# A change to a kernel

A Trainium2 kernel in Tile for eight cores. Each change is traced through the code before it is run; then its result is given, and at the end why.

## The inputs

From the reference program:

~~~python
kernel_name = 'mk_macaron_d2_jaxref_r4_cdb059'
~~~

The reference program's inputs, by name, type and shape, before any split over the cores:

~~~text
L0_attn_emb: bfloat16 [8, 512, 256]
L0_attn_W1: bfloat16 [256, 256]
L0_attn_W2: bfloat16 [256, 256]
L0_attn_W3: bfloat16 [256, 256]
L0_attn_Wo: bfloat16 [256, 256]
L0_ffn_gate_w: bfloat16 [2, 256]
L0_ffn_w1: bfloat16 [2, 256, 1024]
L0_ffn_b1: bfloat16 [2, 1024]
L0_ffn_w2: bfloat16 [2, 1024, 256]
L0_ffn_b2: bfloat16 [2, 256]
L0_ffn_sw1: bfloat16 [256, 1024]
L0_ffn_sb1: bfloat16 [1024]
L0_ffn_sw2: bfloat16 [1024, 256]
L0_ffn_sb2: bfloat16 [256]
L1_attn_Wq: bfloat16 [256, 1024]
L1_attn_Wk: bfloat16 [256, 256]
L1_attn_Wv: bfloat16 [256, 256]
L1_attn_Wo: bfloat16 [1024, 256]
L1_ffn_w_gate: bfloat16 [704, 256]
L1_ffn_w_up: bfloat16 [704, 256]
L1_ffn_w_down: bfloat16 [256, 704]
~~~

## The kernel

This version passes the check below.

~~~python
import math
import numpy as np
import ml_dtypes
import concourse.bass as bass
import concourse.tile as tile
from concourse import mybir
BF = mybir.dt.bfloat16
F32 = mybir.dt.float32
U16 = mybir.dt.uint16
U32 = mybir.dt.uint32
I32 = mybir.dt.int32
ALU = mybir.AluOpType
ACTF = mybir.ActivationFunctionType
AX = mybir.AxisListType
ALL = ("core_a", "core_b", "hbm")
def input_shard_spec():
    return {
        "L0_attn_emb": (ALL, None, None),
        "L1_ffn_w_down": (ALL, None),
    }
def _consts():
    ident = np.eye(128, dtype=np.float32)
    r0 = np.zeros((128, 128), np.float32)
    for i in range(0, 128, 2):
        r0[i + 1, i] = -1.0
        r0[i, i + 1] = 1.0
    r1 = np.zeros((128, 128), np.float32)
    for h in range(0, 128, 64):
        for i in range(32):
            r1[h + i + 32, h + i] = -1.0
            r1[h + i, h + i + 32] = 1.0
    mats = np.concatenate([ident, r0, r1], axis=1).astype(ml_dtypes.bfloat16)
    inv0 = (1.0 / 10000.0 ** (np.arange(0, 32, 2, dtype=np.float32) / np.float32(32))).astype(np.float32)
    t0 = (np.arange(64)[None, :] * 8 + np.arange(8)[:, None]).astype(np.float32)
    f0 = np.repeat(inv0, 2)[:, None, None] * t0[None]
    f0 = np.tile(f0.reshape(32, 512), (4, 1)).astype(np.float32)
    inv1 = (1.0 / 10000.0 ** (np.arange(0, 64, 2, dtype=np.float32) / np.float32(64))).astype(np.float32)
    f1 = np.concatenate([inv1, inv1])[:, None] * np.arange(512, dtype=np.float32)[None]
    f1 = np.tile(f1, (2, 1)).astype(np.float32)
    tabs = np.concatenate([np.cos(f0), np.sin(f0), np.cos(f1), np.sin(f1)], axis=1).astype(ml_dtypes.bfloat16)
    return mats, tabs
class K:
    pass
def kernel(tc: tile.TileContext, ins: dict, outs: list) -> None:
    nc = tc.nc
    from contextlib import ExitStack
    with ExitStack() as ctx:
        _build(ctx, tc, nc, ins, outs)
def _build(ctx, tc, nc, ins, outs):
    P = 128
    out = outs[0]
    cst = ctx.enter_context(tc.tile_pool(name="cst", bufs=1))
    wk = ctx.enter_context(tc.tile_pool(name="wk", bufs=2))
    sm = ctx.enter_context(tc.tile_pool(name="sm", bufs=4))
    ps = ctx.enter_context(tc.psum_pool(name="ps", bufs=1))
    phase = {"first": True}
    SLOTS = {
        "hp": (0, 1, 3),
        "ac": (3, 1, 1),
        "sb": (4, 1, 4),
        "hq": (0, 1, 3),
        "ad": (3, 1, 1),
        "se": (0, 2, 1),
        "st": (0, 2, 2),
        "fc": (0, 1, 2),
        "fd": (2, 1, 2),
        "sf": (0, 1, 2),
        "pr": (2, 1, 2),
        "acc": (4, 1, 2),
        "fa": (4, 1, 2),
        "fb": (6, 1, 2),
    }
    def bank(tag, shape=(512,), dtype=F32):
        b, _, n = SLOTS[tag]
        return ps.tile([P, *shape], dtype, name=tag, tag=tag, bufs=n, offset=b * 2048)
    def acc(tag="acc"):
        return bank("sb" if phase["first"] else tag)
    def trp(cols, tag="acc"):
        return bank("sb" if phase["first"] else tag, (cols * 2 // 2,), BF)
    mats_np, tabs_np = _consts()
    mats_d = nc.inline_tensor(mats_np, name="c_mats")
    tabs_d = nc.inline_tensor(tabs_np, name="c_tabs")
    pid = nc.sync.partition_id()
    blk = tc.block(schedule_with_timeline_sim=True)
    blk.__enter__()
    xb16 = cst.tile([P, 4, 256], BF, name="xb16")
    xv = ins["L0_attn_emb"][0, :, :].rearrange("(t p) e -> p t e", p=P)
    nc.sync.dma_start(xb16[:, 0:2, :], xv[:, 0:2, :])
    gw = cst.tile([P, 2, 256], BF, name="gw")
    nc.scalar.dma_start(gw[:], ins["L0_ffn_gate_w"][:, :].partition_broadcast(P))
    mats = cst.tile([P, 384], BF, name="mats")
    nc.scalar.dma_start(mats[:], mats_d[:, :])
    ident = mats[:, 0:128]
    nc.sync.dma_start(xb16[:, 2:4, :], xv[:, 2:4, :])
    bias_r = cst.tile([24, 128], BF, name="bias_r")
    nc.scalar.dma_start(bias_r[0:16, :], ins["L0_ffn_b1"][:, :].rearrange("e (j p) -> (e j) p", p=P))
    nc.scalar.dma_start(bias_r[16:24, :], ins["L0_ffn_sb1"][:].rearrange("(j p) -> j p", p=P))
    b2r = cst.tile([3, 256], BF, name="b2r")
    nc.scalar.dma_start(b2r[0:2, :], ins["L0_ffn_b2"][:, :])
    nc.scalar.dma_start(b2r[2:3, :], ins["L0_ffn_sb2"][:].rearrange("(o n) -> o n", o=1))
    w1 = []
    w2 = []
    for e in range(3):
        a = cst.tile([P, 2, 1024], BF, name=f"w1_{e}")
        b = cst.tile([P, 8, 256], BF, name=f"w2_{e}")
        src1 = ins["L0_ffn_sw1"][:, :] if e == 2 else ins["L0_ffn_w1"][e, :, :]
        src2 = ins["L0_ffn_sw2"][:, :] if e == 2 else ins["L0_ffn_w2"][e, :, :]
        w1.append((a, src1))
        w2.append((b, src2))
    for e in (2, 0, 1):
        nc.sync.dma_start(w1[e][0][:], w1[e][1].rearrange("(k p) n -> p k n", p=P))
        nc.sync.dma_start(w2[e][0][:], w2[e][1].rearrange("(j p) n -> p j n", p=P))
    w1 = [a for a, _ in w1]
    w2 = [a for a, _ in w2]
    gu_raw = cst.tile([88, 2, 256], BF, name="gu_raw")
    for i, nm in enumerate(("L1_ffn_w_gate", "L1_ffn_w_up")):
        v = ins[nm][:, :].rearrange("(b j) k -> j b k", j=16)
        for jj in range(2):
            nc.sync.dma_start(
                gu_raw[jj * 44 : (jj + 1) * 44, i, :], v[bass.ds(pid * 2 + jj, 1), :, :].rearrange("o b k -> (o b) k")
            )
    dn_raw = cst.tile([32, 704], BF, name="dn_raw")
    nc.sync.dma_start(dn_raw[:], ins["L1_ffn_w_down"][:, :])
    tabs = cst.tile([P, 4, 512], BF, name="tabs")
    nc.sync.dma_start(tabs[:], tabs_d[:, :].rearrange("p (a f) -> p a f", a=4))
    wa_raw = cst.tile([P, 4, 2, 256], BF, name="wa_raw", tag="every", bufs=2)
    for i, nm in enumerate(("L0_attn_W1", "L0_attn_W2", "L0_attn_W3", "L0_attn_Wo")):
        nc.sync.dma_start(wa_raw[:, i, :, :], ins[nm][:, :].rearrange("(m p) e -> p m e", p=P))
    wq_raw = cst.tile([P, 2, 1024], BF, name="wq_raw", tag="every", bufs=2)
    nc.sync.dma_start(wq_raw[:], ins["L1_attn_Wq"][:, :].rearrange("(k p) n -> p k n", p=P))
    wkv = cst.tile([P, 2, 2, 256], BF, name="wkv")
    nc.sync.dma_start(wkv[:, :, 0, :], ins["L1_attn_Wk"][:, :].rearrange("(k p) n -> p k n", p=P))
    nc.sync.dma_start(wkv[:, :, 1, :], ins["L1_attn_Wv"][:, :].rearrange("(k p) n -> p k n", p=P))
    wo1 = cst.tile([P, 8, 256], BF, name="wo1")
    nc.sync.dma_start(wo1[:], ins["L1_attn_Wo"][:, :].rearrange("(c p) n -> p c n", p=P))
    X = [cst.tile([P, 256], F32, name=f"X{t}") for t in range(4)]
    mhalf = cst.tile([P, 2], F32, name="mhalf")
    nc.gpsimd.memset(mhalf[:], -0.5)
    ones = cst.tile([P, 128], BF, name="ones")
    nc.vector.memset(ones[:], 1.0)
    gd = cst.tile([P, 256], F32, name="gd")
    nc.vector.tensor_sub(gd[:], gw[:, 1, :], gw[:, 0, :])
    bt = trp(32)
    nc.tensor.transpose(bt[:, 0:24], bias_r[:], ident[0:24, 0:24])
    bias = cst.tile([P, 24], F32, name="bias")
    nc.vector.tensor_copy(bias[:], bt[:, 0:24])
    wq = cst.tile([P, 2, 1024], BF, name="wq")
    wo_pm = cst.tile([P, 2, 256], BF, name="wo_pm")
    def ln_stats(src):
        st = sm.tile([P, 6], F32, name="st")
        nc.vector.bn_stats(st[:], src)
        mv = sm.tile([P, 2], F32, name="mv")
        nc.vector.bn_aggr(mv[:], st[:])
        ve = sm.tile([P, 1], F32, name="ve")
        nc.gpsimd.tensor_scalar(ve[:], mv[:, 1:2], 1e-5, None, ALU.add)
        rs = sm.tile([P, 1], F32, name="rs")
        nc.gpsimd.tensor_tensor(rs[:], ve[:], mhalf[:, 0:1], ALU.pow)
        return mv, rs
    def normed(src, dst, mv, rs, act=False):
        if act:
            nb = sm.tile([P, 1], F32, name="nb")
            nc.vector.scalar_tensor_tensor(nb[:], mv[:, 0:1], -1.0, rs[:], ALU.mult, ALU.mult)
            nc.scalar.activation(dst, src, ACTF.Identity, bias=nb[:], scale=rs[:])
            return
        nc.vector.tensor_scalar(dst, src, mv[:, 0:1], rs[:], ALU.subtract, ALU.mult)
    flip = [0]
    def evac(dst, src):
        flip[0] ^= 1
        if flip[0]:
            nc.vector.tensor_copy(dst, src)
        else:
            nc.scalar.copy(dst, src)
    den = cst.tile([P, 96], F32, name="den")
    flags = cst.tile([P, 8, 2], BF, name="flags")
    def guard_send():
        lo = sm.tile([P, 96], F32, name="lo", bufs=1)
        nc.vector.tensor_scalar(lo[:], den[:], 1e-30, None, ALU.is_gt)
        ok = sm.tile([P, 96], BF, name="okb", bufs=1)
        nc.vector.scalar_tensor_tensor(ok[:], den[:], 1e30, lo[:], ALU.is_lt, ALU.mult)
        okm = sm.tile([P, 1], F32, name="okm", bufs=1)
        nc.vector.tensor_reduce(okm[:], ok[:], axis=AX.X, op=ALU.min)
        bad = sm.tile([P, 2], BF, name="bad", bufs=1)
        nc.vector.tensor_scalar(bad[:], okm[:].to_broadcast([P, 2]), -1.0, 1.0, ALU.mult, ALU.add)
        a = acc()
        nc.tensor.matmul(a[:, 0:2], lhsT=ones[:], rhs=bad[:], start=True, stop=True)
        fl = sm.tile([P, 2], BF, name="fl", bufs=1)
        nc.vector.tensor_copy(fl[:], a[:, 0:2])
        with tc.collective(replica_groups=[list(range(8))], shared_outs=[flags[:]], sems=1) as cc:
            (recv,) = cc.sems
            inc = cc.remote_dma_broadcast_einops(flags[:], fl[:], remote_sem=recv, repeat="R p f -> S p R f")
            cc.wait_inc(recv, inc, acquire=[flags[:]])
    def guard_value():
        m = sm.tile([1, 1], I32, name="anybad", bufs=1)
        nc.vector.tensor_reduce(m[:], flags[0:1, :, :], axis=AX.XY, op=ALU.max)
        return nc.values_load(m[0:1, 0:1], min_val=0, max_val=128)
    def true_max_exp(dst, lhsT, rhs, scale):
        sp = acc("sb" if phase["first"] else "sf")
        w = 512 // len(rhs)
        for i, r in enumerate(rhs):
            nc.tensor.matmul(sp[:, w * i : w * i + w], lhsT=lhsT, rhs=r, start=True, stop=True)
        mx = sm.tile([P, 1], F32, name="mx")
        nc.vector.tensor_reduce(mx[:], sp[:], axis=AX.X, op=ALU.max)
        nm = sm.tile([P, 1], F32, name="nm")
        nc.vector.tensor_scalar(nm[:], mx[:], -scale, None, ALU.mult)
        e = wk.tile([P, 512], BF, name="esafe", tag="A")
        nc.scalar.activation(e[:], sp[:], ACTF.Exp, bias=nm[:], scale=scale)
        tp = trp(512)
        for kt in range(4):
            nc.tensor.transpose(tp[:, kt * 128 : (kt + 1) * 128], e[:, kt * 128 : (kt + 1) * 128], ident)
        nc.scalar.copy(dst, tp[:].rearrange("p (k q) -> p k q", k=4))
    def ffn0_prep(tiles, hold, first):
        nt = len(tiles)
        xTs = wk.tile([P, 2, nt * 128], BF, name=f"xTs{nt}")
        xTe = wk.tile([P, 2, 2, nt * 128], BF, name=f"xTe{nt}")
        hold.append((xTe, xTs))
        src = [xb16[:, t, :] if first else X[t][:] for t in tiles]
        lns = [ln_stats(s) for s in src]
        yield "D", 0.45 * nt, 1.1
        xns = []
        for q in range(nt):
            mv, rs = lns[q]
            xn = wk.tile([P, 3, 256], BF, name="xn3", bufs=3)
            normed(src[q], xn[:, 2, :], mv, rs)
            xns.append(xn)
            tp = trp(256, "hq")
            for k in range(2):
                nc.tensor.transpose(tp[:, k * 128 : (k + 1) * 128], xn[:, 2, k * 128 : (k + 1) * 128], ident)
            nc.scalar.copy(xTs[:, :, q * 128 : (q + 1) * 128], tp[:].rearrange("p (k t) -> p k t", k=2))
            yield "D", 0.35, 0.1
        for q in range(nt):
            mv, rs = lns[q]
            xn = xns[q]
            junk = wk.tile([P, 256], F32, name="junk", bufs=1)
            g = sm.tile([P, 1], F32, name="g")
            nc.vector.scalar_tensor_tensor(
                junk[:], src[q], mv[:, 0:1], gd[:], ALU.subtract, ALU.mult, accum_out=g[:]
            )
            m1 = sm.tile([P, 1], F32, name="m1")
            nc.vector.tensor_scalar(m1[:], g[:], 0.0, None, ALU.is_gt)
            nc.vector.tensor_scalar(xn[:, 1, :], xn[:, 2, :], m1[:], None, ALU.mult)
            nc.vector.tensor_sub(xn[:, 0, :], xn[:, 2, :], xn[:, 1, :])
            yield "D", 0.9, 0.2
            tp = trp(512, "hq")
            for e in range(2):
                for k in range(2):
                    nc.tensor.transpose(
                        tp[:, (e * 2 + k) * 128 : (e * 2 + k + 1) * 128], xn[:, e, k * 128 : (k + 1) * 128], ident
                    )
            nc.vector.tensor_copy(
                xTe[:, :, :, q * 128 : (q + 1) * 128], tp[:].rearrange("p (e k t) -> p e k t", e=2, k=2)
            )
            yield "D", 0.35, 0.1
    def ffn0_main(tiles, hold, first, dve):
        xTe, xTs = hold[0]
        nt = len(tiles)
        ac = bank("ac" if phase["first"] else "ad")
        nc.tensor.matmul(
            ac[:, 0 : nt * 256],
            lhsT=ones[0:3, :],
            rhs=b2r[:, :].unsqueeze(1).to_broadcast([3, nt, 256]),
            start=True,
            stop=False,
        )
        todo = []
        def second(item):
            n, e, j, hT = item
            for q in range(nt):
                nc.tensor.matmul(
                    ac[:, q * 256 : (q + 1) * 256],
                    lhsT=hT[:, q * 128 : (q + 1) * 128],
                    rhs=w2[e][:, j, :],
                    start=False,
                    stop=(n == 23 and q == nt - 1),
                )
        w = nt * 128
        for n in range(24):
            e, j = (2, 0, 1)[n // 8], n % 8
            hp = bank("hp" if phase["first"] else "hq")
            for k in range(2):
                nc.tensor.matmul(
                    hp[:, 0:w],
                    lhsT=w1[e][:, k, j * 128 : (j + 1) * 128],
                    rhs=xTs[:, k, :] if e == 2 else xTe[:, e, k, :],
                    start=(k == 0),
                    stop=(k == 1),
                )
            hT = wk.tile([P, w], BF, name=f"hT{nt}", bufs=6)
            bc = bias[:, e * 8 + j : e * 8 + j + 1]
            if n % dve != dve - 1:
                nc.scalar.activation(hT[:], hp[:, 0:w], ACTF.Relu, bias=bc)
            else:
                nc.vector.tensor_scalar(hT[:], hp[:, 0:w], bc, 0.0, ALU.add, ALU.max)
            todo.append((n, e, j, hT))
            if len(todo) > (3 if nt == 2 else 5):
                second(todo.pop(0))
            yield "P", 0.27 * nt, 0.0
        while todo:
            second(todo.pop(0))
        yield "P", 0.5, 0.4
        for q in range(nt):
            t = tiles[q]
            src = xb16[:, t, :] if first else X[t][:]
            nc.vector.scalar_tensor_tensor(X[t][:], ac[:, q * 256 : (q + 1) * 256], 0.5, src, ALU.mult, ALU.add)
        yield "D", 0.35 * nt, 0.15
    waT = cst.tile([P, 3, 2, 256], BF, name="waT")
    woT = cst.tile([P, 2, 256], BF, name="woT")
    def attn0_weights():
        for m in range(2):
            nc.gpsimd.tensor_copy(
                wo_pm[:, m, :].rearrange("p (q s) -> p q s", q=8),
                wa_raw[:, 3, m, :].rearrange("p (s q) -> p q s", q=8),
            )
        for k in range(2):
            for cp in range(2):
                nc.gpsimd.tensor_copy(
                    wq[:, k, cp * 512 : (cp + 1) * 512].rearrange("p (g e d) -> p g e d", g=4, e=2),
                    wq_raw[:, k, cp * 512 : (cp + 1) * 512].rearrange("p (e g d) -> p g e d", e=2, g=4),
                )
        for i in range(3):
            tp = trp(512, "acc")
            for m in range(2):
                for k in range(2):
                    nc.tensor.transpose(
                        tp[:, k * 256 + m * 128 : k * 256 + (m + 1) * 128],
                        wa_raw[:, i, m, k * 128 : (k + 1) * 128],
                        ident,
                    )
            evac(waT[:, i, :, :], tp[:].rearrange("p (k n) -> p k n", k=2))
            yield 2.0
        tp = trp(512, "acc")
        for m in range(2):
            for kc in range(2):
                nc.tensor.transpose(
                    tp[:, kc * 256 + m * 128 : kc * 256 + (m + 1) * 128],
                    wo_pm[:, m, kc * 128 : (kc + 1) * 128],
                    ident,
                )
        evac(woT[:], tp[:].rearrange("p (k n) -> p k n", k=2))
        yield 0.5
    o0 = cst.tile([P, 4, 256], BF, name="o0")
    def attn0(t, safe=False):
        xT = wk.tile([P, 2, 128], BF, name="xTa")
        mv, rs = ln_stats(X[t][:])
        yield "D", 0.45, 1.1
        xn = wk.tile([P, 256], BF, name="xn1")
        normed(X[t][:], xn[:], mv, rs)
        tp = trp(256)
        for k in range(2):
            nc.tensor.transpose(tp[:, k * 128 : (k + 1) * 128], xn[:, k * 128 : (k + 1) * 128], ident)
        nc.vector.tensor_copy(xT[:], tp[:].rearrange("p (k t) -> p k t", k=2))
        yield "D", 0.6, 0.6
        qk = acc()
        for pb in range(8):
            for k in range(2):
                for w in range(2):
                    for g in range(2):
                        r = 32 * (2 * w + g)
                        nc.tensor.matmul(
                            qk[r : r + 32, pb * 64 : (pb + 1) * 64],
                            lhsT=waT[:, w, k, pb * 32 : (pb + 1) * 32],
                            rhs=xT[:, k, g * 64 : (g + 1) * 64],
                            start=(k == 0),
                            stop=(k == 1),
                            tile_position=(0, r),
                        )
        qkb = wk.tile([P, 512], BF, name="qkb", tag="qkb", bufs=2)
        nc.scalar.copy(qkb[:], qk[:])
        A = wk.tile([P, 512], BF, name="A0", tag="A")
        B = wk.tile([P, 512], BF, name="B0", tag="B")
        nc.vector.tensor_mul(A[:], qkb[:], tabs[:, 0, :])
        nc.vector.tensor_mul(B[:], qkb[:], tabs[:, 1, :])
        yield "P", 0.9, 0.6
        yield "D", 0.7, 0.2
        vp = acc()
        for g in range(2):
            for o in range(2):
                for k in range(2):
                    nc.tensor.matmul(
                        vp[64 * o : 64 * o + 64, g * 128 : (g + 1) * 128],
                        lhsT=xT[:, k, g * 64 : (g + 1) * 64],
                        rhs=waT[:, 2, k, :].rearrange("p (kt o d) -> p o kt d", o=2, d=32)[:, o, :, :],
                        start=(k == 0),
                        stop=(k == 1),
                    )
        v0 = wk.tile([P, 2, 4, 33], BF, name="v0")
        nc.gpsimd.memset(v0[:], 1.0)
        nc.vector.tensor_copy(v0[:, :, :, 0:32], vp[:, 0:256].rearrange("p (g kt d) -> p g kt d", g=2, kt=4))
        yield "P", 0.3, 0.0
        rp = [acc("sb"), acc("sb")]
        for w in range(2):
            m = slice(64 * w, 64 * w + 64)
            nc.tensor.matmul(rp[w][0:64, :], lhsT=ident[:, m], rhs=A[:], start=True, stop=False)
            nc.tensor.matmul(
                rp[w][0:64, :], lhsT=mats[:, 128 + 64 * w : 192 + 64 * w], rhs=B[:], start=False, stop=True
            )
        qkT = wk.tile([64, 2, 512], BF, name="qkT0", bufs=2)
        nc.scalar.copy(
            qkT[:, 0, :].rearrange("p (u b s) -> p b u s", u=2, b=8),
            rp[0][0:64, :].rearrange("p (b u s) -> p b u s", b=8, u=2),
        )
        nc.vector.tensor_copy(qkT[:, 1, :], rp[1][0:64, :])
        yield "P", 1.3, 0.2
        yield "D", 0.9, 0.1
        ex = wk.tile([P, 4, 2, 512], BF, name="ex", tag="ex", bufs=3)
        for g in range(2 if safe else 0):
            for c in range(4):
                true_max_exp(
                    ex[:, :, g, c * 128 : (c + 1) * 128],
                    qkT[32 * g : 32 * g + 32, 0, c * 128 : (c + 1) * 128],
                    [qkT[32 * g : 32 * g + 32, 1, 256 * i : 256 * i + 256] for i in range(2)],
                    1.0 / math.sqrt(8.0),
                )
        for kt in range(0 if safe else 4):
            for g in range(2):
                sp = acc("sb")
                nc.tensor.matmul(
                    sp[:],
                    lhsT=qkT[32 * g : 32 * g + 32, 1, kt * 128 : (kt + 1) * 128],
                    rhs=qkT[32 * g : 32 * g + 32, 0, :],
                    start=True,
                    stop=True,
                )
                nc.scalar.activation(ex[:, kt, g, :], sp[:], ACTF.Exp, scale=1.0 / math.sqrt(8.0))
                yield "A", 0.5, 0.0
        yield 0.3
        ac = acc()
        for g in range(2):
            for c in range(4):
                for kt in range(4):
                    nc.tensor.matmul(
                        ac[:, (c * 2 + g) * 33 : (c * 2 + g + 1) * 33],
                        lhsT=ex[:, kt, g, c * 128 : (c + 1) * 128],
                        rhs=v0[:, g, kt, :],
                        start=(kt == 0),
                        stop=(kt == 3),
                    )
        a = ac[:, 0:264].rearrange("p (c g d) -> p c g d", c=4, g=2)
        rd = den[:, t * 8 : t * 8 + 8].rearrange("p (c g d) -> p c g d", c=4, d=1)
        nc.vector.reciprocal(rd, a[:, :, :, 32:33])
        nc.vector.tensor_mul(
            o0[:, :, t * 64 : t * 64 + 64].rearrange("p c (g d) -> p c g d", g=2),
            a[:, :, :, 0:32],
            rd.to_broadcast([P, 4, 2, 32]),
        )
        yield "P", 0.9, 0.2
        yield "D", 0.5, 0.2
    def attn0_out(u):
        for st in range(2):
            t = u * 2 + st
            f = acc()
            for kc in range(2):
                nc.tensor.matmul(
                    f[:, 0:256],
                    lhsT=woT[:, kc, st * 128 : (st + 1) * 128],
                    rhs=o0[:, u * 2 + kc, :],
                    start=(kc == 0),
                    stop=(kc == 1),
                )
            nc.vector.tensor_add(X[t][:], X[t][:], f[:, 0:256])
        yield 1.0
    def quant_w(dst, src, rows, nb):
        n = nb * 16
        am = sm.tile([P, 44], F32, name="am_w", bufs=2)
        nc.vector.tensor_reduce(am[0:rows, 0:nb], src, axis=AX.X, op=ALU.max, apply_absolute_value=True)
        sc = sm.tile([P, 44], F32, name="sc_w", bufs=2)
        nc.vector.tensor_scalar(sc[0:rows, 0:nb], am[0:rows, 0:nb], 1.0 / 6.0, 1e-12, ALU.mult, ALU.max)
        iv = sm.tile([P, 44], F32, name="iv_w", bufs=2)
        nc.vector.reciprocal(iv[0:rows, 0:nb], sc[0:rows, 0:nb])
        nc.vector.tensor_scalar(iv[0:rows, 0:nb], iv[0:rows, 0:nb], 1.0 - 2.0**-22, None, ALU.mult)
        v = wk.tile([P, 704], F32, name="v_w", bufs=1)
        C = wk.tile([P, 704], F32, name="C_w", bufs=1)
        vv = v[0:rows, 0:n].rearrange("p (b j) -> p b j", j=16)
        cv = C[0:rows, 0:n].rearrange("p (b j) -> p b j", j=16)
        nc.vector.tensor_mul(vv, src, iv[0:rows, 0:nb].unsqueeze(2).to_broadcast([rows, nb, 16]))
        nc.vector.tensor_scalar(
            C[0:rows, 0:n].bitcast(U32), v[0:rows, 0:n].bitcast(U32), 0x7F800000, 0x00400000, ALU.bitwise_and, ALU.bitwise_or
        )
        nc.vector.tensor_scalar(C[0:rows, 0:n], C[0:rows, 0:n], 2.0**22, 1.5 * 2.0**22, ALU.mult, ALU.max)
        nc.vector.tensor_add(v[0:rows, 0:n], v[0:rows, 0:n], C[0:rows, 0:n])
        nc.vector.tensor_sub(v[0:rows, 0:n], v[0:rows, 0:n], C[0:rows, 0:n])
        nc.vector.tensor_mul(dst, vv, sc[0:rows, 0:nb].unsqueeze(2).to_broadcast([rows, nb, 16]))
        yield 3.0
    def quant_a(dst, src, nb, floor=1e-12):
        n = nb * 16
        am = sm.tile([P, 44], F32, name="am")
        nc.vector.tensor_reduce(
            am[:, 0:nb], src.rearrange("p j b -> p b j"), axis=AX.X, op=ALU.max, apply_absolute_value=True
        )
        w = n / 1600
        yield "D", 0.06 + 1.7 * w, 0.13
        sc = sm.tile([P, 44], F32, name="sc")
        nc.vector.tensor_scalar(sc[:, 0:nb], am[:, 0:nb], 1.0 / 6.0, floor, ALU.mult, ALU.max)
        i16 = sm.tile([P, 44], BF, name="i16")
        with nc.allow_low_precision("bf16 reciprocal of the block scale"):
            nc.vector.reciprocal(i16[:, 0:nb], sc[:, 0:nb])
        s16 = sm.tile([P, 44], BF, name="s16")
        nc.gpsimd.tensor_copy(s16[:, 0:nb], sc[:, 0:nb])
        yield "D", 0.2 + 0.5 * w, 0.1
        v = wk.tile([P, 704], BF, name="v_a")
        C = wk.tile([P, 704], BF, name="C_a")
        r = wk.tile([P, 704], BF, name="r_a")
        def jb(x):
            return x[:, 0:n].rearrange("p (j b) -> p j b", j=16)
        def bc(x):
            return x[:, 0:nb].unsqueeze(1).to_broadcast([P, 16, nb])
        nc.vector.tensor_mul(jb(v), src, bc(i16))
        yield "D", 0.06 + 0.86 * w, 0.12
        nc.vector.tensor_scalar(C[:, 0:n].bitcast(U16), v[:, 0:n].bitcast(U16), 0x7F80, 0x0040, ALU.bitwise_and, ALU.bitwise_or)
        yield "D", 0.06 + 0.44 * w, 0.12
        nc.vector.tensor_scalar(C[:, 0:n], C[:, 0:n], 64.0, 96.0, ALU.mult, ALU.max)
        yield "D", 0.06 + 0.44 * w, 0.12
        nc.vector.tensor_add(r[:, 0:n], v[:, 0:n], C[:, 0:n])
        yield "D", 0.06 + 0.86 * w, 0.12
        nc.vector.tensor_sub(r[:, 0:n], r[:, 0:n], C[:, 0:n])
        yield "D", 0.06 + 0.86 * w, 0.12
        nc.vector.tensor_mul(dst, jb(r), bc(s16))
        yield "D", 0.06 + 0.86 * w, 0.2
    NG = 544
    mine = cst.tile([P, NG], BF, name="mine")
    G = cst.tile([P, 8, NG], BF, name="G")
    def fp4_weights():
        nc.gpsimd.memset(mine[:], 0.0)
        guq = cst.tile([88, 2, 256], BF, name="guq")
        for i in range(2):
            yield from quant_w(
                guq[:, i, :].rearrange("p (j b) -> p b j", j=16),
                gu_raw[:, i, :].rearrange("p (b j) -> p b j", j=16),
                88,
                16,
            )
        dnq = cst.tile([32, 704], BF, name="dnq")
        yield from quant_w(
            dnq[:, :].rearrange("p (j b) -> p b j", j=16),
            dn_raw[:, :].rearrange("p (b j) -> p b j", j=16),
            32,
            44,
        )
        tp = trp(544, "acc")
        for i in range(2):
            for k in range(2):
                o = i * 176 + k * 88
                nc.tensor.transpose(tp[:, o : o + 88], guq[:, i, k * 128 : (k + 1) * 128], ident[0:88, 0:88])
        for c in range(6):
            o = 352 + c * 32
            f = min(c * 128, 576)
            nc.tensor.transpose(tp[:, o : o + 32], dnq[:, f : f + 128], ident[0:32, 0:32])
        nc.vector.tensor_copy(mine[:, 0:512], tp[:, 0:512])
        nc.vector.tensor_copy(mine[64:128, 512:544], tp[64:128, 512:544])
        with tc.collective(replica_groups=[list(range(8))], shared_outs=[G[:]], sems=1) as cc:
            (recv,) = cc.sems
            inc = cc.remote_dma_broadcast_einops(G[:], mine[:], remote_sem=recv, repeat="R p f -> S p R f")
            cc.wait_inc(recv, inc, acquire=[G[:]])
        yield 1.0
    def ffn1(t, dst, fa, act=True, gate=None, silu=False):
        mv, rs = ln_stats(X[t][:])
        yield "D", 0.45, 1.1
        xn = wk.tile([P, 256], BF, name="xn4", tag="xn1")
        normed(
            X[t][:].rearrange("p (b j) -> p b j", j=16), xn[:].rearrange("p (j b) -> p b j", j=16), mv, rs, act
        )
        yield "A" if act else "D", 0.45, 0.2
        xq = wk.tile([P, 256], BF, name="xq")
        yield from quant_a(xq[:].rearrange("p (j b) -> p j b", j=16), xn[:].rearrange("p (j b) -> p j b", j=16), 16)
        while gate is not None and gate not in done:
            yield 0.2
        tp = trp(256, fa)
        for k in range(2):
            nc.tensor.transpose(tp[:, k * 128 : (k + 1) * 128], xq[:, k * 128 : (k + 1) * 128], ident)
        xqT = wk.tile([P, 2, 128], BF, name="xqT")
        nc.scalar.copy(xqT[:], tp[:].rearrange("p (k t) -> p k t", k=2))
        yield "P", 0.2, 0.2
        yield "A", 0.3, 0.1
        h = wk.tile([P, 2, 352], BF, name="h1")
        def gate_up(hv, i):
            a = acc(fa)
            for k in range(2):
                nc.tensor.matmul(
                    a[:, 0:352],
                    lhsT=xqT[:, k, :],
                    rhs=G[:, hv * 4 : hv * 4 + 4, i * 176 + k * 88 : i * 176 + (k + 1) * 88],
                    start=(k == 0),
                    stop=(k == 1),
                )
            return a
        for hv in range(2):
            ga = gate_up(hv, 0)
            ua = gate_up(hv, 1)
            yield "P", 1.0, 0.1
            th = wk.tile([P, 352], BF, name="th")
            if silu:
                nc.scalar.activation(th[:], ga[:, 0:352], ACTF.Silu)
            else:
                nc.scalar.activation(th[:], ga[:, 0:352], ACTF.Tanh, scale=0.5)
            if act:
                ub = wk.tile([P, 352], BF, name="ub")
                nc.scalar.copy(ub[:], ua[:, 0:352])
            yield "A", 0.7 if act else 0.35, 0.2
            s = th
            if not silu:
                s = wk.tile([P, 352], BF, name="sg")
                nc.vector.scalar_tensor_tensor(s[:], th[:], 1.0, ga[:, 0:352], ALU.add, ALU.mult)
                yield "D", 0.43, 0.1
            nc.vector.tensor_mul(h[:, hv, :], s[:], ub[:] if act else ua[:, 0:352])
            yield "D", 0.25 if act else 0.43, 0.1
        yield 0.05
        hq = wk.tile([P, 704], BF, name="hq")
        yield from quant_a(hq[:].rearrange("p (j b) -> p j b", j=16), h[:].rearrange("p a (j b) -> p (a j) b", j=8), 44, 1e-12 if silu else 2e-12)
        tp = trp(768, fa)
        for c in range(6):
            f = min(c * 128, 576)
            nc.tensor.transpose(tp[:, c * 128 : (c + 1) * 128], hq[:, f : f + 128], ident)
        hT = wk.tile([P, 6, 128], BF, name="hqT")
        nc.scalar.copy(hT[:], tp[:].rearrange("p (c t) -> p c t", c=6))
        yield "P", 0.6, 0.2
        yield "A", 0.7, 0.2
        a = acc(fa)
        for c in range(6):
            nc.tensor.matmul(
                a[:, 0:256],
                lhsT=hT[:, c, :],
                rhs=G[:, :, 352 + c * 32 : 352 + (c + 1) * 32],
                start=(c == 0),
                stop=(c == 5),
            )
        yield "P", 1.0, 0.2
        nc.vector.scalar_tensor_tensor(dst, a[:, 0:256], 0.5 if silu else 0.25, X[t][:], ALU.mult, ALU.add)
        yield "D", 0.35, 0.15
    qTt = [cst.tile([P, 8, 128], BF, name=f"qT{t}") for t in range(4)]
    kTt = [cst.tile([P, 2, 128], BF, name=f"kT{t}") for t in range(4)]
    v1t = [cst.tile([P, 4, 65], BF, name=f"v1_{t}") for t in range(4)]
    xT1t = [None] * 4
    PRE = ("pr", "pr", "fa", "fb")
    def rotate1(t, dst, A, B, n, copy):
        rp = acc(PRE[t])
        nc.tensor.matmul(rp[:, 0 : n * 128], lhsT=ident, rhs=A, start=True, stop=False)
        nc.tensor.matmul(rp[:, 0 : n * 128], lhsT=mats[:, 256:384], rhs=B, start=False, stop=True)
        copy(dst, rp[:, 0 : n * 128].rearrange("p (m t) -> p m t", m=n))
    def attn1_keys(t):
        copy = nc.scalar.copy if t < 2 else nc.vector.tensor_copy
        eng = "A" if t < 2 else "D"
        nc.gpsimd.memset(v1t[t][:], 1.0)
        xT1 = xT1t[t] = wk.tile([P, 2, 128], BF, name="xT1", bufs=4)
        ts = slice(t * 128, t * 128 + 128)
        mv, rs = ln_stats(X[t][:])
        yield "D", 0.45, 1.2
        xn = wk.tile([P, 256], BF, name="xn1")
        normed(X[t][:], xn[:], mv, rs, t < 2)
        tp = trp(256, PRE[t])
        for k in range(2):
            nc.tensor.transpose(tp[:, k * 128 : (k + 1) * 128], xn[:, k * 128 : (k + 1) * 128], ident)
        copy(xT1[:], tp[:].rearrange("p (k t) -> p k t", k=2))
        yield eng, 0.5, 0.4
        yield eng, 0.3, 0.2
        kp = acc(PRE[t])
        for m in range(2):
            for k in range(2):
                nc.tensor.matmul(
                    kp[:, m * 128 : (m + 1) * 128],
                    lhsT=wkv[:, k, 0, m * 128 : (m + 1) * 128],
                    rhs=xT1[:, k, :],
                    start=(k == 0),
                    stop=(k == 1),
                )
        kb = wk.tile([P, 2, 128], BF, name="kb")
        copy(kb[:], kp[:, 0:256].rearrange("p (m t) -> p m t", m=2))
        kA = wk.tile([P, 2, 128], BF, name="kA")
        kB = wk.tile([P, 2, 128], BF, name="kB")
        nc.vector.tensor_mul(kA[:], kb[:], tabs[:, 2, ts].unsqueeze(1).to_broadcast([P, 2, 128]))
        nc.vector.tensor_mul(kB[:], kb[:], tabs[:, 3, ts].unsqueeze(1).to_broadcast([P, 2, 128]))
        yield "P", 0.5, 0.1
        yield eng, 0.3, 0.1
        yield "D", 0.4, 0.1
        rotate1(t, kTt[t][:], kA[:], kB[:], 2, copy)
        yield "P", 0.3, 0.1
        vp = acc(PRE[t])
        for k in range(2):
            nc.tensor.matmul(vp[:, 0:256], lhsT=xT1[:, k, :], rhs=wkv[:, k, 1, :], start=(k == 0), stop=(k == 1))
        copy(v1t[t][:, :, 0:64], vp[:, 0:256].rearrange("p (c d) -> p c d", c=4))
        yield eng, 0.6, 0.1
    def attn1_queries(t):
        copy = nc.scalar.copy if t < 2 else nc.vector.tensor_copy
        xT1 = xT1t[t]
        ts = slice(t * 128, t * 128 + 128)
        qb = wk.tile([P, 8, 128], BF, name="qb", tag="qb", bufs=1)
        for h in range(0, 8, 4):
            qp = acc(PRE[t])
            qv = qp[:].rearrange("p (m t) -> p m t", m=4)
            for m in range(4):
                for k in range(2):
                    nc.tensor.matmul(
                        qv[:, m, :],
                        lhsT=wq[:, k, (h + m) * 128 : (h + m + 1) * 128],
                        rhs=xT1[:, k, :],
                        start=(k == 0),
                        stop=(k == 1),
                    )
            nc.scalar.copy(qb[:, h : h + 4, :], qv)
            yield "P", 1.0, 0.0
        A = wk.tile([P, 8, 128], BF, name="A1", tag="A")
        B = wk.tile([P, 8, 128], BF, name="B1", tag="B")
        yield "A", 1.0, 0.2
        for h in range(0, 8, 4):
            nc.vector.tensor_mul(
                A[:, h : h + 4, :], qb[:, h : h + 4, :], tabs[:, 2, ts].unsqueeze(1).to_broadcast([P, 4, 128])
            )
            nc.vector.tensor_mul(
                B[:, h : h + 4, :], qb[:, h : h + 4, :], tabs[:, 3, ts].unsqueeze(1).to_broadcast([P, 4, 128])
            )
        yield "D", 1.35, 0.1
        for h in range(0, 8, 4):
            rotate1(t, qTt[t][:, h : h + 4, :], A[:, h : h + 4, :], B[:, h : h + 4, :], 4, copy)
        yield "P", 1.0, 0.1
        yield "A" if t < 2 else "D", 1.0, 0.1
    def attn1(qts, ready, safe=False):
        o = {}
        def av(unit, e):
            qt, cp, ex = unit
            if cp == 0 and e == 0:
                o[qt] = wk.tile([P, 1024], BF, name="o1")
            c = 2 * cp + e
            ac = acc()
            for g in range(4):
                for kt in range(4):
                    nc.tensor.matmul(
                        ac[:, g * 65 : (g + 1) * 65],
                        lhsT=ex[:, kt, e, g * 128 : (g + 1) * 128],
                        rhs=v1t[kt][:, c, :],
                        start=(kt == 0),
                        stop=(kt == 3),
                    )
            a = ac[:, 0:260].rearrange("p (g d) -> p g d", g=4)
            s0 = 32 + qt * 16 + c * 4
            rd = den[:, s0 : s0 + 4].unsqueeze(2)
            nc.vector.reciprocal(rd, a[:, :, 64:65])
            nc.vector.tensor_mul(
                o[qt][:, c * 256 : (c + 1) * 256].rearrange("p (g d) -> p g d", g=4),
                a[:, :, 0:64],
                rd.to_broadcast([P, 4, 64]),
            )
        def finish(qt):
            tp = trp(1024)
            for c in range(8):
                nc.tensor.transpose(tp[:, c * 128 : (c + 1) * 128], o[qt][:, c * 128 : (c + 1) * 128], ident)
            oT = wk.tile([P, 8, 128], BF, name="oT", bufs=1)
            (nc.vector.tensor_copy if qt < 2 else nc.scalar.copy)(oT[:], tp[:].rearrange("p (c t) -> p c t", c=8))
            yield "P", 0.5, 0.1
            yield "D", 0.6, 0.1
            f = acc()
            for c in range(8):
                nc.tensor.matmul(f[:, 0:256], lhsT=oT[:, c, :], rhs=wo1[:, c, :], start=(c == 0), stop=(c == 7))
            nc.vector.tensor_add(X[qt][:], X[qt][:], f[:, 0:256])
            ready.add(("attn1", qt))
        def score(unit, kt, st="st"):
            qt, cp, ex = unit
            sp = bank(st, (2, 512))
            for e in range(2):
                nc.tensor.matmul(
                    sp[:, e, :],
                    lhsT=kTt[kt][64 * e : 64 * e + 64, cp, :],
                    rhs=qTt[qt][64 * e : 64 * e + 64, cp * 4 : cp * 4 + 4, :],
                    start=True,
                    stop=True,
                )
            nc.scalar.activation(ex[:, kt, :, :], sp[:], ACTF.Exp, scale=0.125)
        def new(qt, cp):
            return (qt, cp, wk.tile([P, 4, 2, 512], BF, name="ex1", tag="ex", bufs=3))
        early = {}
        if not safe:
            for qt, cp, need in ((0, 0, "k0"), (0, 1, "k0"), (1, 0, "k1")):
                early[qt, cp] = None
            for upto in range(3):
                while f"k{upto}" not in ready or (upto < 2 and f"r{upto}" not in ready):
                    yield 0.2
                for u in early:
                    if u[0] > upto:
                        continue
                    if early[u] is None:
                        early[u] = new(*u)
                        kts = range(upto + 1)
                    else:
                        kts = [upto]
                    for kt in kts:
                        score(early[u], kt, "se")
                        yield "A", 0.9, 0.0
            while "k3" not in ready:
                yield 0.2
        yield "ahead", 4.0
        prev = None
        for qt in qts:
            for cp in range(2):
                while not safe and f"r{qt}" not in ready:
                    yield 0.2
                unit = early.get((qt, cp)) or new(qt, cp)
                if safe:
                    for e in range(2):
                        for g in range(4):
                            true_max_exp(
                                unit[2][:, :, e, g * 128 : (g + 1) * 128],
                                qTt[qt][64 * e : 64 * e + 64, cp * 4 + g, :],
                                [kTt[i][64 * e : 64 * e + 64, cp, :] for i in range(4)],
                                0.125,
                            )
                for kt in range(4):
                    if not safe and not ((qt, cp) in early and kt < 3):
                        score(unit, kt)
                        yield "A", 0.9, 0.0
                if prev is not None:
                    for e in range(2):
                        av(prev, e)
                        yield "P", 0.8, 0.0
                if prev is not None and prev[1] == 1:
                    yield from finish(prev[0])
                prev = unit
        ready.add("scores")
        av(prev, 0)
        av(prev, 1)
        yield "P", 1.6, 0.3
        yield from finish(prev[0])
        yield "P", 1.0, 0.1
        yield "D", 0.4, 0.1
    done = set()
    def run(*gens):
        live = [[0.0, i, g[1] if isinstance(g, tuple) else g] for i, g in enumerate(gens)]
        ahead = [g[0] if isinstance(g, tuple) else 0.0 for g in gens]
        free = {}
        while live:
            it = min(live, key=lambda x: (x[0] - ahead[x[1]], x[1]))
            try:
                step = next(it[2])
            except StopIteration:
                live.remove(it)
                continue
            if isinstance(step, tuple) and step[0] == "ahead":
                ahead[it[1]] = step[1]
                continue
            if isinstance(step, tuple):
                it[0] = free[step[0]] = max(it[0], free.get(step[0], 0.0)) + step[1]
                step = step[2]
            it[0] += step
    def chain(*gens):
        for g in gens:
            yield from g
    def task(name, gen, *after):
        while not all(a in done for a in after):
            yield 0.2
        yield from gen
        done.add(name)
    def send(t):
        every = cst.tile([P, 8, 256], BF, name="every", tag="every", bufs=2)
        with tc.collective(replica_groups=[list(range(8))], shared_outs=[every[:]], sems=1) as cc:
            (recv,) = cc.sems
            inc = cc.remote_dma_broadcast_einops(every[:], Y[t][:], remote_sem=recv, repeat="R p f -> S p R f")
            cc.wait_inc(recv, inc, acquire=[every[:]])
        nc.sync.dma_start(out[:, t * 128 : (t + 1) * 128, :].rearrange("r p f -> p r f"), every[:])
        yield 0.5
    Y = [cst.tile([P, 256], BF, name=f"Y{t}") for t in range(4)]
    def lazy(f, *a):
        yield from f(*a)
    def once(f):
        f()
        yield 0.5
    def network():
        ca = [[0, 1], [2, 3]]
        cb = [[0], [1], [2], [3]]
        ha = [[] for _ in ca]
        hb = [[] for _ in cb]
        tasks = []
        for i, c in enumerate(ca):
            tasks.append(task(f"p{i}", ffn0_prep(c, ha[i], True), *([f"p{i - 1}"] if i else [])))
        for i, c in enumerate(ca):
            tasks.append(
                task(f"f{i}", lazy(ffn0_main, c, ha[i], True, 2 if i else 4), f"p{i}", *([f"f{i - 1}"] if i else []))
            )
        tasks.append(task("wa", attn0_weights(), "p1"))
        tasks.append(task("wf", fp4_weights(), "f1"))
        for t in range(4):
            tasks.append(task(f"a{t}", attn0(t), f"f{t // 2}", "wa"))
        tasks.append(task("u0", attn0_out(0), "a0", "a1", "a2", "a3"))
        tasks.append(task("u1", attn0_out(1), "u0"))
        run(*tasks)
        tasks = []
        phase["first"] = False
        for i, c in enumerate(cb):
            after = ["u0" if c[0] < 2 else "u1"] + ([f"g{i - 2}"] if i > 1 else [])
            tasks.append((1.0, task(f"q{i}", ffn0_prep(c, hb[i], False), *after)))
        for i, c in enumerate(cb):
            after = [f"q{i}"] + ([f"g{i - 1}"] if i else [])
            tasks.append((1.0, task(f"g{i}", lazy(ffn0_main, c, hb[i], False, 4), *after)))
        for t in range(4):
            tasks.append((0.1 * (4 - t), task(f"h{t}", ffn1(t, X[t][:], ("fa", "fb")[t % 2], silu=t < 2), f"g{[0,1,2,3][t]}")))
        for t in range(4):
            tasks.append((-0.2, task(f"k{t}", attn1_keys(t), f"h{t}")))
        for t in range(4):
            tasks.append((-0.5 if t < 2 else -1.2, task(f"r{t}", lazy(attn1_queries, t), f"k{t}")))
        tasks.append((-1.0, task("at", attn1(range(4), done), "k0")))
        for t in range(4):
            tasks.append(task(f"y{t}", ffn1(t, Y[t][:], ("fb", "fb", "fc", "fd")[t], t > 0, "scores" if t > 1 else None, t > 1), ("attn1", t)))
            if t == 3:
                tasks.append(task("gs", once(guard_send), "s2"))
            tasks.append(task(f"s{t}", send(t), f"y{t}", *(["gs"] if t == 3 else [])))
        run(*tasks)
    network()
    blk.__exit__(None, None, None)
    anybad = guard_value()
    with tc.If(anybad != 0):
        hold = [[], [], [], []]
        halves = ([0, 1], [2, 3])
        phase["first"] = True
        for i, c in enumerate(halves):
            run(chain(ffn0_prep(c, hold[i], True), lazy(ffn0_main, c, hold[i], True, 2)))
        run(chain(*[attn0(t, True) for t in range(4)], attn0_out(0), attn0_out(1)))
        phase["first"] = False
        for i, c in enumerate(halves):
            run(chain(ffn0_prep(c, hold[2 + i], False), lazy(ffn0_main, c, hold[2 + i], False, 2)))
        run(chain(*[ffn1(t, X[t][:], "fa") for t in range(4)], *[lazy(f, t) for t in range(4) for f in (attn1_keys, attn1_queries)]))
        for t in range(4):
            run(chain(attn1([t], set(), True), ffn1(t, Y[t][:], "fb"), send(t)))
~~~

## The check

Each version is built for the chip and then run in the instruction-level simulator with its race detector on. The run must end, and the outputs must be finite and agree with the reference within bounds. A version can fail by a data race, a semaphore race, a deadlock, NaN or inf, wrong values, a read of memory that it has not written, or a refusal by the build. The simulator fills memory that was never written with NaN and refuses most reads of bytes that still belong to an earlier tile. Tile gives a tile its slot at its first write; tiles of one tag take their slots in the order in which the code first writes them, while other ready work may be reordered; a deadlock over slots is found when the kernel is built.

## Change 1, to the kernel above

~~~diff
--- before.py
+++ after.py
@@ -887,9 +887,9 @@
             after = [f"q{i}"] + ([f"g{i - 1}"] if i else [])
             tasks.append((1.0, task(f"g{i}", lazy(ffn0_main, c, hb[i], False, 4), *after)))
         for t in range(4):
-            tasks.append((0.1 * (4 - t), task(f"h{t}", ffn1(t, X[t][:], ("fa", "fb")[t % 2], silu=t < 2), f"g{[0,1,2,3][t]}")))
+            tasks.append(((0.4, 0.3, 0.8, 1.2)[t], task(f"h{t}", ffn1(t, X[t][:], ("fa", "fb")[t % 2], silu=False), f"g{[0,1,2,3][t]}")))
         for t in range(4):
-            tasks.append((-0.2, task(f"k{t}", attn1_keys(t), f"h{t}")))
+            tasks.append(((-0.2, -0.2, 0.2, 1.2)[t], task(f"k{t}", attn1_keys(t), f"h{t}")))
         for t in range(4):
             tasks.append((-0.5 if t < 2 else -1.2, task(f"r{t}", lazy(attn1_queries, t), f"k{t}")))
         tasks.append((-1.0, task("at", attn1(range(4), done), "k0")))
~~~

### Trace

1. The hunk in `network()`:
   - `h{t}` leads become 0.4, 0.3, 0.8, 1.2 (before: 0.4, 0.3, 0.2, 0.1). `silu=t < 2` becomes `silu=False`, so h0 and h1 join h2 and h3 on the Tanh branch. Touched: tags `th`, `sg`, `fa` (banks 4, 5), `fb` (banks 6, 7), the `quant_a` floor, the final factor.
   - `k{t}` leads become -0.2, -0.2, 0.2, 1.2. Touched: emission order of `attn1_keys`, with `PRE` banks `pr` 2-3, `fa`, `fb`, and tags `xn1`, `kb`, `kA`, `kB`.

2. Are values right for h0 and h1? `th` = tanh(0.5g), then `scalar_tensor_tensor(s[:], th[:], 1.0, ga[:, 0:352], ALU.add, ALU.mult)` gives (1+tanh(g/2))·g = 2·silu(g). `h` is thus doubled. The floor is `1e-12 if silu else 2e-12`, so the scale doubles with it, and the write-back `0.5 if silu else 0.25` halves it. The result is 0.5·silu(g)·u in both branches. Only bf16 rounding differs.

3. Operand legality of the newly taken branch: VectorE reads `th` in SBUF and `ga` in PSUM, one PSUM tensor input, within what the Trainium skill's PSUM page permits. With `act=True`, `ub` is SBUF and the next multiply has no PSUM input. `sg` is `[P, 352]` bf16 in `wk`, a tag that h2 and h3 already write, so no new space is needed.

4. Does `ga` live longer matter? On the Silu branch its last reader is ACT; now it is the DVE step after one yield. For h0, hv=0: ga and ua take both `fa` slots with no yield between them; hv=1 repeats that after both were read. If h2 emits its `fa` transpose between, it waits for h0's reads of ga or ua, which need only `th`, `sg` and `ub`. Neither comes from h2's pending transpose.

5. What do leads do? `run` picks the smallest `x[0] - ahead[x[1]]`; they alter emission order only. Dependencies by name stay: `k{t}` after `h{t}`, `r{t}` after `k{t}`, `at` after `k0`, and `done.add(name)` runs after the last emission. X[t] is written by `h{t}` before `attn1_keys(t)` reads it, in every order.

6. Can reordering close a slot cycle? First candidate: `v_a`, `C_a`, `r_a`, two slots each. A cycle needs three `quant_a` in flight, the last to write `v_a` writing `C_a` before both earlier ones. Before, leads fell with t; now h3 leads h0 by 0.8, h1 by 0.9, h2 by 0.4, so overtaking is conceivable. The y tasks cannot join: they need `("attn1", t)`, emitted after `while "k3" not in ready`, hence after h3.

7. How many h overlap? `g{i}` follows `g{i-1}`: 24 steps of 0.27 plus tail, about 8 apart. From the yields, h's first `quant_a` runs about 2.2 to 4.9 after its start, its second about 11.5 to 16. With h1 at 8, h2 at 16, h3 at 24: h1's second is near 19.5-24, h2's first near 18-21, h3's first near 26-29, h2's second near 27.5-32. Two overlap; a third would need strong DVE delay plus a double overtake. Unlikely, though the model's contention was not run in full.

8. `xqT`, two slots, is held across both `hv` trips, about 5.5 to 11.5 after start. With starts 8 apart at most two are live, so the h2-transpose-holds-`fa` and waits-for-`xqT` cycle lacks its third holder.

9. Now `k2` and `k3`. `kp`, `kb`, `kA`, `kB` are emitted with no yield between; `rotate1` comes later. A third `kA` waits for an earlier `rotate1`, which needs `pr` or `fa` while k3 uses `fb`; k3 holds only `fb` tiles. h1, the other `fb` user, does not need k3, and h3 is complete by then.

10. Earlier k3 lets `attn1` reach `yield "ahead", 4.0` sooner. `qT` is still guarded by `while not safe and f"r{qt}" not in ready`. The av tiles in `acc` (banks 4, 5, shared with `fa`) are written and read in one uninterrupted emission. `qb` has one slot: if r3 waits for r2, it can hold both `fb` banks while r2 works on `fa`.

11. Collectives: `fp4_weights`, `send` and `guard_send` keep their gates. `s3` still follows `gs`, which follows `s2`. All cores run identical emission; no semaphore line changed.

12. Weighing: the arithmetic closes through 0.25 and 2e-12. The riskiest new access is the first `C_a` write of h3, ahead of h1 and h2; the `g{i - 1}` chaining in `after` spaces the h tasks enough that only two quantisers should overlap. A slot deadlock is the remaining possibility. Forecast: the version should pass.

Verdict before the run: it passes the check (chance of passing: 75 in 100).

### Result

The version passed the check.

## Why change 1 passed

A near version deadlocked:

~~~text
concourse.bass_interp.DeadlockException: Deadlock detected!
Tile v_a_2414 (needed by I-2417, InstTensorTensor from kernel.py::506) is waiting for a slot of tag 'v_a' (without tag= or offset=, a tile's tag is its name) of pool 'wk' (bufs=2); all of that tag's slots are held by v_a_2367, v_a_2395.
If the tiles on a line above must be live at the same time, raise bufs= for their tag or give some of them another tag.
Core 0, ins I-2418, InstTensorScalarPtr from kernel.py::508 deadlocked waiting for instruction I-2417, InstTensorTensor from kernel.py::506 to complete in instruction I-2418
[cut]
~~~

From that version to this one:

~~~diff
--- before.py
+++ after.py
@@ -888,10 +888,10 @@
             tasks.append((1.0, task(f"g{i}", lazy(ffn0_main, c, hb[i], False, 4), *after)))
         for t in range(4):
-            tasks.append(((0.4, 0.3, 1.5, 3.0)[t], task(f"h{t}", ffn1(t, X[t][:], ("fa", "fb")[t % 2], silu=False), f"g{[0,1,2,3][t]}")))
+            tasks.append(((0.4, 0.3, 0.8, 1.2)[t], task(f"h{t}", ffn1(t, X[t][:], ("fa", "fb")[t % 2], silu=False), f"g{[0,1,2,3][t]}")))
         for t in range(4):
-            tasks.append(((-0.5, -0.5, 0.5, 3.0)[t], task(f"k{t}", attn1_keys(t), f"h{t}")))
+            tasks.append(((-0.2, -0.2, 0.2, 1.2)[t], task(f"k{t}", attn1_keys(t), f"h{t}")))
         for t in range(4):
-            tasks.append((-1.5, task(f"r{t}", lazy(attn1_queries, t), f"k{t}")))
-        tasks.append((-2.0, task("at", attn1(range(4), done), "k0")))
+            tasks.append((-0.5 if t < 2 else -1.2, task(f"r{t}", lazy(attn1_queries, t), f"k{t}")))
+        tasks.append((-1.0, task("at", attn1(range(4), done), "k0")))
         for t in range(4):
             tasks.append(task(f"y{t}", ffn1(t, Y[t][:], ("fb", "fb", "fc", "fd")[t], t > 0, "scores" if t > 1 else None, t > 1), ("attn1", t)))
~~~

The easiest place to break was the two-slot tags of `quant_a`, above all `v = wk.tile([P, 704], BF, name="v_a")`. Leads change only the order in which `run` emits steps, through `min(live, key=lambda x: (x[0] - ahead[x[1]], x[1]))`. That order fixes which quantiser first writes `v_a`, `C_a` and `r_a`. A third quantiser's `v_a` must wait until an earlier one's last reader, `nc.vector.tensor_add(r[:, 0:n], v[:, 0:n], C[:, 0:n])`, has been placed.

The near version led h by 1.5 and 3.0 for t = 2, 3 and k by 0.5 and 3.0, and also moved r and `at` to -1.5 and -2.0. Its message says that `v_a_2414` waits for a slot while `v_a_2367` and `v_a_2395` hold both, and that I-2418 waits for I-2417: three quantisers overlapped in first-write order. The lines printed do not show which h or y tasks they belong to, nor the rest of the cycle.

Here the h leads stop at 0.8 and 1.2, and r and `at` keep their old values; the build found an order with no cycle. The chaining `[f"g{i - 1}"]` is in the near version too, so it does not by itself keep three quantisers apart; the two versions differ only in leads, and the pair does not tell which lead decides. The numeric side is closed by `0.5 if silu else 0.25` and `2e-12`.

On a chip. No chip run of this version is shown, and a pass in the simulator leaves that open.

The trace in hindsight. The forecast was right. Steps 6 and 7 decided it: step 6 named the tag family that deadlocks in the near version, and step 7 argued from timing that three quantisers would not overlap. Step 7's "about 8 apart" and its overlap table are an estimate, not a run of `run`; the pass settles that this order builds, not those times.

Step 8 overstates the hold of `xqT`: its last readers are the matmuls that open the second `hv` trip. Step 9's account of `kp`, `kb`, `kA`, `kB` and `rotate1` is right. Its "k3 holds only `fb` tiles" is true of PSUM alone, since k3 also holds `xT1` and `kb` when it writes `kA`, and h1 is not "the other `fb` user", since r3, y0 and y1 take that tag as well. Its "h3 is complete by then" holds through `f"h{t}"`. Step 6's "overtaking is conceivable" was right; "the y tasks cannot join" holds, since y0 needs `("attn1", 0)`, emitted after the `k3` wait. Step 6's condition, "the last to write `v_a` writing `C_a` before both earlier ones", is too narrow: the `tensor_add` that last reads `v_a` is also the first write of `r_a`, so a third quantiser that comes first on `r_a` can close the same cycle.

To carry over. When a change alters only emission priorities in a Tile kernel, check for each small-`bufs` tag whether one user more than it has slots can have its first write emitted before the earlier holders' last readers, and whether those readers can wait in turn for that user through another tag, since the build can then deadlock with every data dependency intact.
